# Row maxima for the softmax shift: block transpose on the Vector engine in place of the TensorE "max" jobs, with a four-part shift load

A Trainium2 kernel in raw Bass, reviewed for correctness before it was run.

## The reference

~~~python
import numpy as np
import jax
import jax.numpy as jnp
def _softmax(x, axis=-1):
    return jax.nn.softmax(x, axis=axis)
def _gelu(x):
    return jax.nn.gelu(x, approximate=True)
def _silu(x):
    return jax.nn.silu(x)
def _sigmoid(x):
    return jax.nn.sigmoid(x)
def _layernorm(x, axis=-1, eps=1e-05):
    m = jnp.mean(x, axis=axis, keepdims=True)
    v = jnp.var(x, axis=axis, keepdims=True)
    return (x - m) / jnp.sqrt(v + eps)
def _scatter_add(tgt, idx, src, axis=0):
    return tgt.at[idx].add(src)
def _segment_sum(src, seg, n):
    return jax.ops.segment_sum(src, seg, n)
kernel_name = 'mk_seq_postln_d1_jaxref_r8_02c4b4'
def setup_inputs(seed: int=0):
    np.random.seed(seed)
    _w = jnp.asarray
    def _L0_attn_setup():
        import jax, jax.numpy as jnp
        import numpy as np
        DIM = 128
        HEADS = 16
        DIM_HEAD = DIM // HEADS
        LATENT = DIM // 4
        SCALE = DIM_HEAD ** (-0.5)
        key = jax.random.key(seed)
        ks = jax.random.split(key, 8)
        B, S = (2, 256)
        init = lambda k, shape, fan_in: jax.random.normal(k, shape, jnp.float32) * fan_in ** (-0.5)
        return {'x': jax.random.normal(ks[0], (B, S, DIM), jnp.float32), 'Wq': init(ks[1], (DIM, DIM), DIM), 'bq': jnp.zeros((DIM,), jnp.float32), 'Wl': init(ks[2], (DIM, LATENT), DIM), 'bl': jnp.zeros((LATENT,), jnp.float32), 'Wk': init(ks[3], (LATENT, DIM), LATENT), 'bk': jnp.zeros((DIM,), jnp.float32), 'Wv': init(ks[4], (LATENT, DIM), LATENT), 'bv': jnp.zeros((DIM,), jnp.float32), 'Wo': init(ks[5], (DIM, DIM), DIM), 'bo': jnp.zeros((DIM,), jnp.float32)}
    _L0_attn_in = _L0_attn_setup()
    def _L0_ffn_setup():
        import jax, jax.numpy as jnp
        import numpy as np
        B, L, H, E, FF, C = (4, 256, 128, 8, 512, 2)
        key = jax.random.key(seed)
        ks = jax.random.split(key, 6)
        s = 0.02
        return {'x': jax.random.normal(ks[0], (B, L, H), dtype=jnp.float32), 'Wg': jax.random.normal(ks[1], (H, E), dtype=jnp.float32) * s, 'W1': jax.random.normal(ks[2], (E, H, FF), dtype=jnp.float32) * s, 'b1': jnp.zeros((E, FF), dtype=jnp.float32), 'W2': jax.random.normal(ks[3], (E, FF, H), dtype=jnp.float32) * s, 'b2': jnp.zeros((E, H), dtype=jnp.float32)}
    _L0_ffn_in = _L0_ffn_setup()
    _d = {'L0_attn_x': _L0_attn_in['x'], 'L0_attn_Wq': _L0_attn_in['Wq'], 'L0_attn_bq': _L0_attn_in['bq'], 'L0_attn_Wl': _L0_attn_in['Wl'], 'L0_attn_bl': _L0_attn_in['bl'], 'L0_attn_Wk': _L0_attn_in['Wk'], 'L0_attn_bk': _L0_attn_in['bk'], 'L0_attn_Wv': _L0_attn_in['Wv'], 'L0_attn_bv': _L0_attn_in['bv'], 'L0_attn_Wo': _L0_attn_in['Wo'], 'L0_attn_bo': _L0_attn_in['bo'], 'L0_ffn_Wg': _L0_ffn_in['Wg'], 'L0_ffn_W1': _L0_ffn_in['W1'], 'L0_ffn_b1': _L0_ffn_in['b1'], 'L0_ffn_W2': _L0_ffn_in['W2'], 'L0_ffn_b2': _L0_ffn_in['b2']}
    _x0 = _d['L0_attn_x']
    _d['L0_attn_x'] = jax.random.normal(jax.random.fold_in(jax.random.key(seed), 1), (16, 256, 128), dtype=_x0.dtype)
    del _x0
    return _d
def reference(L0_attn_x, L0_attn_Wq, L0_attn_bq, L0_attn_Wl, L0_attn_bl, L0_attn_Wk, L0_attn_bk, L0_attn_Wv, L0_attn_bv, L0_attn_Wo, L0_attn_bo, L0_ffn_Wg, L0_ffn_W1, L0_ffn_b1, L0_ffn_W2, L0_ffn_b2):
    def _L0_attn_ref(x, Wq, bq, Wl, bl, Wk, bk, Wv, bv, Wo, bo):
        import jax, jax.numpy as jnp
        import numpy as np
        DIM = 128
        HEADS = 16
        DIM_HEAD = DIM // HEADS
        LATENT = DIM // 4
        SCALE = DIM_HEAD ** (-0.5)
        B, S, D = x.shape
        H, Dh = (HEADS, DIM_HEAD)
        q = (x @ Wq + bq).reshape(B, S, H, Dh)
        latent = x @ Wl + bl
        k = (latent @ Wk + bk).reshape(B, S, H, Dh)
        v = (latent @ Wv + bv).reshape(B, S, H, Dh)
        scores = jnp.einsum('bihd,bjhd->bhij', q, k) * SCALE
        attn = jax.nn.softmax(scores, axis=-1)
        out = jnp.einsum('bhij,bjhd->bihd', attn, v).reshape(B, S, D)
        out = out @ Wo + bo
        return out
    def _L0_ffn_ref(x, Wg, W1, b1, W2, b2):
        import jax, jax.numpy as jnp
        import numpy as np
        B, L, H, E, FF, C = (4, 256, 128, 8, 512, 2)
        b, l, h = x.shape
        e = Wg.shape[1]
        n = b * l
        k = min(max(int(n * C / e), 1), n)
        xt = x.reshape(n, h)
        S = jax.nn.sigmoid(xt @ Wg).T
        G, I = jax.lax.top_k(S, k)
        ex = xt[I]
        hid = jax.nn.gelu(jnp.einsum('ekh,ehf->ekf', ex, W1) + b1[:, None, :], approximate=False)
        out = (jnp.einsum('ekf,efh->ekh', hid, W2) + b2[:, None, :]) * G[..., None]
        new_x = jnp.zeros_like(xt).at[I.reshape(-1)].add(out.reshape(-1, h))
        return new_x.reshape(b, l, h)
    x = L0_attn_x
    x = _layernorm(x + _L0_attn_ref(x, L0_attn_Wq, L0_attn_bq, L0_attn_Wl, L0_attn_bl, L0_attn_Wk, L0_attn_bk, L0_attn_Wv, L0_attn_bv, L0_attn_Wo, L0_attn_bo), axis=-1)
    x = _layernorm(x + _L0_ffn_ref(x, L0_ffn_Wg, L0_ffn_W1, L0_ffn_b1, L0_ffn_W2, L0_ffn_b2), axis=-1)
    return x
_drawn_inputs = setup_inputs
def setup_inputs(seed=0):
    import zlib
    import numpy as np
    out = dict(_drawn_inputs(seed))
    spreads = {'L0_attn_bq': (0.0, 0.436),
     'L0_attn_bl': (0.0, 0.1),
     'L0_attn_bk': (0.0, 0.8),
     'L0_attn_bv': (0.0, 0.1),
     'L0_attn_bo': (0.0, 0.1),
     'L0_ffn_b1': (0.0, 0.427),
     'L0_ffn_b2': (0.0, 0.1)}
    factors = {}
    for name, (base, spread) in spreads.items():
        noise = np.random.default_rng([zlib.crc32(name.encode()), seed]).standard_normal(out[name].shape)
        drawn = base * np.exp(spread * noise) if base else spread * noise
        out[name] = jnp.asarray(drawn.astype(out[name].dtype))
    for name, factor in factors.items():
        out[name] = (out[name] * factor).astype(out[name].dtype)
    return out
~~~

## The kernel before

This version passed the check below.

Parts that the change does not touch are left out, as marked.

~~~python
from contextlib import ExitStack
import concourse.bass as bass
from concourse import mybir
P = 128
ALU = mybir.AluOpType
ACT = mybir.ActivationFunctionType
AX = mybir.AxisListType.X
F32 = mybir.dt.float32
F32R = mybir.dt.float32r
BF16 = mybir.dt.bfloat16
F16 = mybir.dt.float16
I32 = mybir.dt.int32
U32 = mybir.dt.uint32
BATCHES, SEQ, D = 16, 256, 128
HEADS, DH, LATENT = 16, 8, 32
EXPERTS, FF = 8, 512
TOKENS = BATCHES * SEQ
CAPACITY = TOKENS * 2 // EXPERTS
TILES = TOKENS // P
PAIRS = BATCHES // 2
NPART = TILES * EXPERTS
SCALE = DH ** -0.5
EPS = 1e-5
NR = NG = 4
TERMS = 3
GATED = D + EXPERTS
CHUNKS = CAPACITY // P
SEARCH_STEPS = 12
FBLK = FF // P
SPARSE = EXPERTS - 1
DENSE = SPARSE
WINDOW = 3
SEARCH_UNITS, PRODUCT_UNITS = 3, (8, 6)
GROUPS = [(0, 2), (2, SPARSE - 2)]
HOT_TILES = [16, 4]
HOT_PARTS = [TILES // tiles for tiles in HOT_TILES]
EARLY_TURN = (1, 6)
BLOCKS = [[(0, 2)], [(2, 4), (6, SPARSE - 6)]]
TURN_CHUNK = 3
ID_BASE = TOKENS // 2
ALL_HEADS = BATCHES * HEADS
LEAD = 14
AFTER_PV = LEAD + HEADS + 2
PREP_AT = {"xT": -6, "k": -4, "q": -1, "v": 25, "xg": 18}
MAX_AT = 5
TAIL_AT = {"norm": 3, "oT": 6, "y": 10}
STATS_AT, RAW_AT = 12, 2
SLOTS, LOAD_X_AT = 3, 4
N_PERMS = 4 * 2
PREP_STEPS = 2 * HEADS
def schedule():
    at = {}
    for p in range(1, PAIRS):
        for job, step in PREP_AT.items():
            at.setdefault(PREP_STEPS * (p - 1) + (step if p > 1 else max(step, 0)), []).append((job, p))
    for m in range(BATCHES * NG):
        at.setdefault(NR * m + MAX_AT, []).append(("max", m))
    for b in range(BATCHES):
        for job, step in TAIL_AT.items():
            at.setdefault(HEADS * b + AFTER_PV + step, []).append((job, b))
    return at
JOBS_AT = schedule()
PROLOGUE = [(job, 0) for job in PREP_AT]
NUMBER = {job: n for n, job in enumerate(PROLOGUE + [job for step in sorted(JOBS_AT) for job in JOBS_AT[step]])}
STEPS = AFTER_PV + HEADS * (BATCHES - 1) + STATS_AT + 1
class Count:
# ... lines 67 to 73 left out
def post_ln_layer(nc, x, Wq, bq, Wl, bl, Wk, bk, Wv, bv, Wo, bo, Wg, W1, b1, W2, b2, out):
    with ExitStack() as ctx:
        def sb(name, shape, dt=F32):
            return ctx.enter_context(nc.sbuf_tensor(name, shape, dt))
        def psum(name, shape):
            return ctx.enter_context(nc.psum_tensor(name, shape, F32))
        def sem(name):
            return ctx.enter_context(nc.semaphore(name))
        q_split = nc.dram_tensor("q_split", [2, NR, 1 + TERMS, DH, NG, 2, SEQ], F32, kind="Internal").ap()
        k_split = nc.dram_tensor("k_split", [2, NR, 1 + TERMS, DH, NG, 2, SEQ], F32, kind="Internal").ap()
        x1_table = nc.dram_tensor("x1_table", [TOKENS, GATED], F32, kind="Internal").ap()
        summed = nc.dram_tensor("summed", [TOKENS, D], F32, kind="Internal").ap()
# ... lines 86 to 111 left out
        bv_col, wo_bv = sb("bv_col", [P, 1]), sb("wo_bv", [P, P])
        kq_full = sb("kq_full", [P, 2, 2 * SEQ])
        k_full, q_full = kq_full[:, 0], kq_full[:, 1]
        k_hi, k_lo = sb("k_hi", [P, 2 * SEQ], F32R), sb("k_lo", [P, 2 * SEQ], F32R)
        q_hi, q_lo = sb("q_hi", [P, 2 * SEQ], F32R), sb("q_lo", [P, 2 * SEQ], F32R)
        v_stage = sb("v_stage", [P, 4, D])
        v_ones = sb("v_ones", [P, 2, 2, HEADS, 32])
        q_stack = sb("q_stack", [P, SLOTS, NR, NG, SEQ], F32R)
        k_stack = sb("k_stack", [P, 2, NG, 2, SEQ], F32R)
        row_max = sb("row_max", [P, NG, 2 * NR])
        shift_t = sb("shift_t", [2 * NR, NG, P], F32R)
        probs = sb("probs", [P, 8, 2 * SEQ])
        oT_raw = sb("oT_raw", [P, 2, SEQ])
        den = sb("den", [P, 2 * HEADS])
        o_nat, oT = sb("o_nat", [P, 2, D]), sb("oT", [P, SEQ])
        stats = sb("stats", [P, TILES, 6])
        mean2, gap, square = sb("mean2", [P, TILES]), sb("gap", [P, TILES]), sb("square", [P, TILES])
        neg_mean = sb("neg_mean", [P, TILES])
        turned_w = sb("turned_w", [P, 2, P])
        xc_all = sb("xc_all", [P, TILES, D])
# ... lines 132 to 144 left out
        hi_done, k_hi_done, q_hi_done = sem("hi_done"), sem("k_hi_done"), sem("q_hi_done")
        k_cut, q_cut = sem("k_cut"), sem("q_cut")
        k_stored, q_stored = sem("k_stored"), sem("q_stored")
        q_in, k_in = [sem(f"q_in{i}") for i in range(SLOTS)], [sem(f"k_in{i}") for i in range(2)]
        shift_in = [sem(f"shift_in{i}") for i in range(NG)]
        first_full, first_free = sem("first_full"), sem("first_free")
        second_full, exp_done = sem("second_full"), sem("exp_done")
        v_ready, pv_done, o_copied = sem("v_ready"), sem("pv_done"), sem("o_copied")
        den_done, stats_done = sem("den_done"), sem("stats_done")
        indices_set, linked_step = sem("indices_set"), sem("linked_step")
        wg_summed, wg_centred = sem("wg_summed"), sem("wg_centred")
        w_turned, w_copied, g_made, g_kept = sem("w_turned"), sem("w_copied"), sem("g_made"), sem("g_kept")
        var_made, means_made = sem("var_made"), sem("means_made")
        lg = sb("lg", [P, TILES, EXPERTS])
        lgT = sb("lgT", [P, 2 * P])
        abs_col, abs_row, bound = sb("abs_col", [P, 1]), sb("abs_row", [1, 1]), sb("bound", [1, 1])
        bound_col = sb("bound_col", [P, 1])
        quarters, widths = sb("quarters", [P, SEARCH_STEPS + 1, 4]), sb("widths", [P, SEARCH_STEPS + 1, 4])
        thr, next_thr = sb("thr", [P, 4]), sb("next_thr", [P, 4])
# ... lines 164 to 231 left out
        SCATTERED = 16 * CHUNKS
        SPARSE_BLOCKS, DENSE_BLOCKS = 2 * SPARSE, TILES // 4 - WINDOW
# ... lines 234 to 240 left out
        def last_free(engine, job):
            if NUMBER[job] >= 2:
                engine.wait_ge(job_free[NUMBER[job] % 2], NUMBER[job] // 2)
        def made(engine, job):
            engine.wait_ge(job_full[NUMBER[job] % 2], NUMBER[job] // 2 + 1)
        def copied_out(engine, job):
            engine.wait_ge(job_free[NUMBER[job] % 2], NUMBER[job] // 2 + 1)
        x_tiled = x.rearrange("b (s p) d -> p (b s) d", p=P)
        summed_rows = summed.rearrange("(t p) d -> p t d", p=P)
        out_rows = out.rearrange("b (s p) d -> p (b s) d", p=P)
        N_WEIGHTS, N_LATE, N_EXPERTS, N_BLOCKS = 8, 3, 2, 3
        BY_DVE = 2
        QT = TILES // 4
        @block.sync
        def _(sp):
            sp.dma_start(rows[:, 0:4, 0:D], x_tiled[:, 0:4]).then_inc(x_in[0], 16)
            for dst, src in ((wl[:], Wl), (bl_col[0:LATENT], bl.unsqueeze(1)), (wk_nat[:], Wk),
                             (wv[LATENT:LATENT + 1], bv.unsqueeze(0))):
                sp.dma_start(dst, src).then_inc(weights_in, 16)
            def write_blocks(ring):
                block_of = lambda split, first, last: split[ring, :, 0, first:last].rearrange("r d g s i -> r (d g s i)")
                sp.dma_start(block_of(q_split, 0, DH), probs[0:NR * 2 * DH, 0:2]).then_inc(blocks_out[ring], 16)
                sp.dma_start(block_of(k_split, 1, DH), probs[0:NR * 2 * (DH - 1), 0:2]).then_inc(blocks_out[ring], 16)
                sp.dma_start(block_of(k_split, 0, 1), probs[0:NR * 2, 2:4]).then_inc(blocks_out[ring], 16)
            sp.wait_ge(zeros_set, 2)
            write_blocks(0)
            sp.dma_start(rows[:, 4:8, 0:D], x_tiled[:, 4:8]).then_inc(x_in[1], 16)
            late_loads = [(bo_all[:], bo.unsqueeze(0).to_broadcast([P, D])), (wo, Wo), (wg[:], Wg)]
            assert len(late_loads) == N_LATE
            for dst, src in late_loads:
                sp.dma_start(dst, src).then_inc(late_in, 16)
            def load_shift(m):
                b, r = divmod(m, NR)
                copied_out(sp, ("max", m))
                sp.dma_start(q_stack[32 * r:32 * r + 1, b % SLOTS, r].rearrange("p g i -> p (g i)").bitcast(F32),
                             shift_t[:, r].bitcast(F32)).then_inc(shift_in[r], 16)
            def load_w1(e, side):
                sp.dma_start(w1_buf[:, side], W1[e]).then_inc(w1_in[side], 16)
            def load_w2(e, side):
                sp.dma_start(w2_buf[:, side], W2[e].rearrange("(c f) h -> f c h", f=P)).then_inc(w2_in[side], 16)
            write_blocks(1)
            expert_loads = [(b2_all[:], b2.rearrange("e h -> (e h)").unsqueeze(0).to_broadcast([P, EXPERTS * D])),
                            (b1_rows[:], b1.rearrange("e (c f) -> (e c) f", f=P))]
            for m in range(BATCHES * NG):
                load_shift(m)
            for dst, src in expert_loads:
                sp.dma_start(dst, src).then_inc(experts_in, 16)
            for side in range(2):
                load_w1(side, side)
                load_w2(side, side)
            sp.wait_ge(v_ready, 2 * BATCHES)
            sp.dma_start(dense_w1, W1[DENSE]).then_inc(dense_w_in, 16)
            made(sp, ("v", PAIRS - 1))
            sp.dma_start(dense_w2, W2[DENSE].rearrange("(c f) h -> f c h", f=P)).then_inc(dense_w_in, 16)
            sp.wait_ge(rows_scaled, TILES)
            sp.dma_start(summed.rearrange("(t p) d -> p t d", p=P), rows[:, :, 0:D]).then_inc(sum_out, 16)
            sp.wait_ge(gates_made, 1)
            sp.dma_start(x1_table.rearrange("(t p) d -> p t d", p=P), rows[:]).then_inc(table_out, 16)
            for e in range(2, SPARSE):
                sp.wait_ge(up_full, 8 * (e - 1))
                load_w1(e, e % 2)
                sp.wait_ge(down_full, 2 * (e - 1))
                load_w2(e, e % 2)
            for e in range(SPARSE):
                sp.wait_ge(scattered[e], SCATTERED)
            for q in range(4):
                sp.dma_start(acc[:, q * QT:(q + 1) * QT], summed_rows[:, q * QT:(q + 1) * QT]).then_inc(f_in[q], 16)
            for q in range(4):
                sp.wait_ge(f_done, (QT - BY_DVE) * (q + 1))
                sp.wait_ge(f_done_too, BY_DVE * (q + 1))
                sp.dma_start(out_rows[:, q * QT:(q + 1) * QT], xc_all[:, q * QT:(q + 1) * QT]).then_inc(f_out, 16)
            sp.wait_ge(f_out, 64)
        @block.gpsimd
        def _(pool):
            g = nc.gpsimd
            g.memset(ident[:], 0.0).then_inc(hi_done, 1)
            pool.wait_ge(hi_done, 1)
            g.affine_select(out=ident[:], in_=ident[:], compare_op=ALU.not_equal, fill=1.0, base=0,
                            pattern=[[-1, P]], channel_multiplier=1).then_inc(consts_set, 1)
            g.memset(ones[:], 1.0).then_inc(consts_set, 1)
            g.memset(eps_col[:], EPS).then_inc(consts_set, 1)
            g.memset(probs[:, 0:2], 0.0).then_inc(zeros_set, 1)
            g.memset(probs[0:4 * NR, 2:4], 1.0).then_inc(zeros_set, 1)
            g.memset(v_ones[:], 0.0).then_inc(hi_done, 1)
            pool.wait_ge(hi_done, 2)
            for i in range(2):
                at = i * (DH + 1) + DH
                ins = g.memset(v_ones[:, :, :, i::2, at:at + 1], 1.0)
            ins.then_inc(consts_set, 1)
            def split(p):
                for job, full, hi, lo_, hi_sem, cut_sem, stored, dram, hi_terms in (
                        ("k", k_full, k_hi, k_lo, k_hi_done, k_cut, k_stored, k_split, (1, 3)),
# ... lines 333 to 344 left out
                    if p >= 2 and job == "q":
                        for b in (2 * p - 4, 2 * p - 3):
                            pool.wait_ge(q_in[b % SLOTS], 16 * NR * (b // SLOTS + 1))
                    for t in hi_terms:
                        g.dma_start(dram[p % 2, :, t].rearrange("r d g s i -> r (d g s i)"),
# ... lines 350 to 361 left out
            def load_q(b):
                if b == 2:
                    pool.wait_ge(padding_set, SLOTS)
                if b >= SLOTS:
                    pool.wait_ge(second_full, HEADS * (b - SLOTS + 1))
                pool.wait_ge(q_stored, 16 * TERMS * (b // 2 + 1))
                for r in range(NR):
                    g.dma_start(q_stack[32 * r:32 * r + 32, b % SLOTS, r].bitcast(F32),
                                q_split[b // 2 % 2, r, :, :, :, b % 2].rearrange("t d g i -> (t d) g i")
                                ).then_inc(q_in[b % SLOTS], 16)
            def copy_v(b):
                side = b % 2
                if b >= 2:
                    pool.wait_ge(pv_done, NG * (b - 1))
                src = v_stage[:, 2 * side:2 * side + 2].rearrange("p j (h d) -> p j h d", h=HEADS)
                for i in range(2):
                    at = i * (DH + 1)
                    g.tensor_copy(v_ones[:, side, :, i::2, at:at + DH], src[:, :, i::2]).then_inc(v_ready, 1)
            def add_bias(p):
                these = rows[:, 4 * p:4 * p + 4, 0:D]
# ... lines 382 to 419 left out
            for part in range(HOT_PARTS[0]):
                ts = slice(part * HOT_TILES[0], (part + 1) * HOT_TILES[0])
                pool.wait_ge(hot_b_made, part + 1)
                ids = token_id[:, ts].unsqueeze(2).unsqueeze(3).to_broadcast([P, HOT_TILES[0], GROUPS[0][1], 32])
                g.tensor_tensor(hot_b[0][:, ts], hot_b[0][:, ts], ids, ALU.mult).then_inc(hot_id_made[0], 1)
            every, halves = range(CHUNKS), (range(CHUNKS // 2), range(CHUNKS // 2, CHUNKS))
            def gather(e, chunks=every):
# ... lines 427 to 434 left out
            def scatter(e, chunks=every):
                if e:
                    pool.wait_ge(scattered[e - 1], SCATTERED)
                for c in chunks:
                    pool.wait_ge(y_made, CHUNKS * e + c + 1)
                    g.indirect_dma_start(summed, bass.IndirectOffsetOnAxis(ap=index[:, e, c:c + 1], axis=0),
                                         y_out[:, e % 2, c], None, compute_op=ALU.add).then_inc(scattered[e], 16)
            pool.wait_ge(found, 1)
            pool.wait_ge(table_out, 16)
# ... lines 444 to 463 left out
        def _(act):
# ... lines 465 to 468 left out
            def evacuate(job, n):
# ... lines 470 to 484 left out
                else:
                    ins = s.copy(oT[:], bank[:, 0:SEQ])
                ins.then_inc(job_free[NUMBER[(job, n)] % 2], 1)
            act.wait_ge(consts_set, 3)
            s.activation(warm[:], eps_col[:, 0:1], ACT.Exp).then_inc(warmed, 1)
# ... lines 490 to 494 left out
            for step in range(STEPS):
# ... lines 496 to 502 left out
                if k == 0 and 1 <= b <= BATCHES:
                    act.wait_ge(pv_done, NG * b)
                    if b >= 2:
                        made(act, ("norm", b - 2))
# ... lines 507 to 512 left out
                if r == 0 and m >= 2:
                    act.wait_ge(pv_done, m - 1)
                s.activation(probs[:, NR * (m % 2) + r], ps_second[:, head % 2], ACT.Exp, scale=SCALE).then_inc(exp_done, 1)
            act.wait_ge(var_made, 1)
            s.activation(rstd[:], var_all[:], ACT.Sqrt, bias=eps_col[:, 0:1], scale=1.0 / D).then_inc(var_rooted, 1)
# ... lines 518 to 540 left out
            for part in range(HOT_PARTS[1]):
                act.wait_ge(hot_b_made, HOT_PARTS[0] + part + 1)
                for t in range(part * HOT_TILES[1], (part + 1) * HOT_TILES[1]):
                    flat = hot_b[1][:, t].rearrange("p e s -> p (e s)")
                    ins = s.activation(flat, flat, ACT.Copy, scale=token_id[:, t:t + 1])
                ins.then_inc(hot_id_made[1], 1)
            def gelu(blk, fs):
                for f in fs:
# ... lines 549 to 582 left out
        def _(pe):
            t_ = nc.tensor
            pe.wait_ge(consts_set, 2)
            def run_job(job, n):
# ... lines 587 to 592 left out
                elif job == "k":
                    copied_out(pe, ("xT", n))
                    mm = t_.matmul(bank, wk_x, xT[:], start=True, stop=True)
                elif job == "q":
                    mm = t_.matmul(bank, wq[:], xT[:], start=True, stop=True)
                elif job == "v":
                    for c in range(4):
                        o = bank[:, c * D:(c + 1) * D]
                        mm = t_.matmul(o, xT[:, c * P:(c + 1) * P], wv_x, start=True, stop=True)
                elif job == "max":
                    pe.wait_ge(first_free, NR * (n + 1))
                    mm = t_.transpose(bank[0:2 * NR, 0:P], row_max[:, n % NG], ident[:])
                elif job == "norm":
                    pe.wait_ge(o_copied, n + 1)
                    for i in range(2):
                        for slot_ in range(2):
                            mm = t_.transpose(bank[:, (2 * i + slot_) * P:(2 * i + slot_ + 1) * P],
                                              oT_raw[:, slot_, i * P:(i + 1) * P], ident[:])
                elif job == "oT":
                    copied_out(pe, ("norm", n))
                    for i in range(2):
# ... lines 614 to 624 left out
            def first_pass(u):
# ... lines 626 to 628 left out
                if head == 0:
                    if b < 2:
                        pe.wait_ge(k_half_in[b], 16)
                    elif side == 0:
                        pe.wait_ge(k_in[ring], 16 * ((b + 2) // 4))
                    pe.wait_ge(q_in[b % SLOTS], 16 * NR * (b // SLOTS + 1))
                if u >= 3:
                    pe.wait_ge(first_free, u - 2)
                for i in range(2):
                    mm = t_.matmul(ps_first[:, u % 3, i * SEQ:(i + 1) * SEQ], q_stack[:, b % SLOTS, r, gg, i * P:(i + 1) * P],
                                   k_stack[:, ring, gg, side], start=True, stop=True)
                mm.then_inc(first_full, 1)
            def second_pass(u):
                b, head = divmod(u, HEADS)
                r, gg = divmod(head, NG)
                ring, side = b // 2 % 2, b % 2
                if gg == 0:
                    pe.wait_ge(shift_in[r], 16 * (b + 1))
                if u == 0:
                    pe.wait_ge(g_kept, 1)
                if u >= 2:
                    pe.wait_ge(exp_done, u - 1)
                for j in range(2):
                    mm = t_.matmul(ps_second[:, u % 2, j * SEQ:(j + 1) * SEQ], k_stack[:, ring, gg, side, j * P:(j + 1) * P],
                                   q_stack[:, b % SLOTS, r, gg], start=True, stop=True)
                mm.then_inc(second_full, 1)
            def pv(m):
                b, r = divmod(m, NR)
                pe.wait_ge(exp_done, NG * (m + 1))
                if r == 0:
                    pe.wait_ge(v_ready, 2 * (b + 1))
# ... lines 660 to 669 left out
            pe.wait_ge(weights_in, 16 * N_WEIGHTS)
            t_.transpose(ps_second[0:LATENT, 1, 0:P], wl[:], ident[:]).then_inc(wl_turned, 1)
            pe.wait_ge(perm_done, N_PERMS)
            pe.wait_ge(latent_one, 1)
# ... lines 674 to 688 left out
            pe.wait_ge(bo_ready, 1)
            t_.transpose(ps_second[:, 0, P:2 * P], bo_all[:], ident[:]).then_inc(w_turned, 1)
            pe.wait_ge(wg_centred, 1)
            run_job("xg", 0)
# ... lines 693 to 709 left out
            t_.transpose(ps_second[:, 0, 0:EXPERTS * FBLK], b1_rows[:],
                         ident[0:EXPERTS * FBLK, 0:EXPERTS * FBLK]).then_inc(tensor_step, 1)
            pe.wait_ge(lg_made, 1)
            for i in range(2):
# ... lines 714 to 716 left out
            pe.wait_ge(vector_step, stepped.next())
            t_.transpose(ps_pv[0:1, 0, 0:P], abs_col[:], ident[:]).then_inc(tensor_step, 1)
            pe.wait_ge(vector_step, stepped.next())
            t_.matmul(ps_a[:, 0:1], ones[0:1, :], bound[:], start=True, stop=True).then_inc(tensor_step, 1)
# ... lines 721 to 749 left out
            FIRST_UNITS, UNITS = 2 * FBLK, 4 * FBLK + 1
# ... lines 751 to 887 left out
                if blk < SPARSE_BLOCKS:
                    up(blk, (0, 1))
                if blk % 2 and blk < 2 * DENSE_BLOCKS:
                    dense_turn(blk // 2)
                down(blk - 1)
        @block.vector
        def _(dve):
            v = nc.vector
            v.memset(bl_col[LATENT:LATENT + 1], 1.0).then_inc(latent_one, 1)
            v.memset(q_stack[:, 0].bitcast(F32), 0.0).then_inc(padding_set, 1)
            dve.wait_ge(weights_in, 16 * N_WEIGHTS)
            for nat, perm in ((wq_nat[:], wq[:]), (wk_nat[:], wk[:]), (bias_rows[:, 0], bias_perm[:, 0]),
                              (bias_rows[:, 1], bias_perm[:, 1])):
                for slot_ in range(2):
                    half = slice(slot_ * D // 2, (slot_ + 1) * D // 2)
                    v.tensor_copy(perm[:, half].rearrange("p (h d g) -> p h d g", h=2, d=DH),
                                  nat[:, half].rearrange("p (g h d) -> p h d g", g=NG, h=2)).then_inc(perm_done, 1)
            dve.wait_ge(wl_turned, 1)
            v.tensor_copy(wlT[:], ps_second[0:LATENT, 1, 0:P]).then_inc(wl_copied, 1)
# ... lines 907 to 911 left out
            v.tensor_copy(fused[:].rearrange("p a b -> p (a b)"), ps_second[:, 0, 0:2 * P]).then_inc(fused_copied, 1)
            dve.wait_ge(bias_out, 2)
            dve.wait_ge(late_in, 16 * N_LATE)
            v.tensor_scalar(wo_bv[:], wo, bv_col[:, 0:1], None, ALU.mult).then_inc(wo_scaled, 1)
            dve.wait_ge(bo_summed, 1)
            v.tensor_tensor(bo_all[:], bo_all[:], ps_pv[:, 1, 0:D], ALU.add).then_inc(bo_ready, 1)
            def take_maxima(u):
                m, r = divmod(u, NR)
                dve.wait_ge(first_full, u + 1)
                if r == 0 and m >= NG:
                    made(dve, ("max", m - NG))
                v.tensor_reduce(row_max[:, m % NG, 2 * r:2 * r + 2], ps_first[:, u % 3].rearrange("p (i j) -> p i j", i=2),
                                AX, ALU.max).then_inc(first_free, 1)
            def evacuate(job, n):
                if job not in ("max", "norm", "y", "xg"):
                    return
                made(dve, (job, n))
                bank = bank_of((job, n))
                if job == "max":
                    if n >= NG:
                        dve.wait_ge(shift_in[n % NG], 16 * (n // NG))
                    ins = v.tensor_scalar(shift_t[:, n % NG], bank[0:2 * NR, 0:P], -1.0, None, ALU.mult)
                elif job == "norm":
                    raw = bank.rearrange("p (x c) -> p x c", c=32)[:, :, 0:2 * (DH + 1)].rearrange("p x (h c) -> p x h c", h=2)
                    dens = den[:].rearrange("p (x h) -> p x h", h=2)
                    v.reciprocal(dens.unsqueeze(3), raw[:, :, :, DH:DH + 1]).then_inc(den_done, 1)
                    dve.wait_ge(den_done, n + 1)
                    if n:
                        made(dve, ("oT", n - 1))
                    ins = v.tensor_tensor(o_nat[:].rearrange("p i (y h d) -> p (i y) h d", h=2, d=DH), raw[:, :, :, 0:DH],
                                          dens.unsqueeze(3).to_broadcast([P, 2 * DH, 2, DH]), ALU.mult)
                elif job == "y":
                    dve.wait_ge(rows_biased, n // 2 + 1)
                    copied_out(dve, ("xg", n // 2))
                    both = bank[:, 0:2 * GATED].rearrange("p (i d) -> p i d", i=2)
                    v.tensor_tensor(xc_all[:, 2 * n:2 * n + 2], both[:, :, 0:D], rows[:, 2 * n:2 * n + 2, 0:D], ALU.add)
                    ins = v.tensor_tensor(logits[:, 2 * n:2 * n + 2], both[:, :, D:GATED], logits[:, 2 * n:2 * n + 2], ALU.add)
                else:
                    ins = v.tensor_tensor(logits[:, 4 * n:4 * n + 4], bank[:, 0:4 * EXPERTS].rearrange("p (c e) -> p c e", c=4),
                                          bo_g[:].unsqueeze(1).to_broadcast([P, 4, EXPERTS]), ALU.add)
                ins.then_inc(job_free[NUMBER[(job, n)] % 2], 1)
            def take_stats(b):
                copied_out(dve, ("y", b))
                for i in range(2):
                    v.bn_stats(stats[:, 2 * b + i], xc_all[:, 2 * b + i]).then_inc(stats_done, 1)
            dve.wait_ge(wg_summed, 1)
            v.scalar_tensor_tensor(out=wgc[:], in0=ps_second[:, 1, 0:EXPERTS], scalar=-1.0 / D, in1=wg[:],
                                   op0=ALU.mult, op1=ALU.add).then_inc(wg_centred, 1)
            dve.wait_ge(w_turned, 1)
            v.tensor_copy(turned_w[:].rearrange("p a b -> p (a b)"), ps_second[:, 0, 0:2 * P]).then_inc(w_copied, 1)
            dve.wait_ge(g_made, 1)
# ... lines 963 to 972 left out
            v.tensor_copy(token_id[:], token_i[:])
            v.tensor_scalar(part_i[:, 0:1], part_i[:, 0:1], EXPERTS - 1, None, ALU.bitwise_and).then_inc(linked_step, 1)
            dve.wait_ge(linked_step, linked.next())
            v.tensor_scalar(part_i[:, 1:2], part_i[:, 1:2], 3, None, ALU.arith_shift_right).then_inc(linked_step, 1)
            dve.wait_ge(linked_step, linked.next())
            v.tensor_copy(part_f[:], part_i[:]).then_inc(linked_step, 1)
            dve.wait_ge(linked_step, linked.next())
            v.tensor_scalar(same_e[:], col_i[:, 0], part_f[:, 0:1], None, ALU.is_equal).then_inc(linked_step, 1)
            dve.wait_ge(linked_step, linked.next())
            v.tensor_copy(same_eb[:], same_e[:]).then_inc(linked_step, 1)
            dve.wait_ge(linked_step, linked.next())
            v.scalar_tensor_tensor(out=before_b[:], in0=col_i[:, 1], scalar=part_f[:, 1:2], in1=same_e[:],
                                   op0=ALU.is_gt, op1=ALU.mult).then_inc(linked_step, 1)
            dve.wait_ge(linked_step, linked.next())
            for slot_ in range(1, SLOTS):
                v.memset(q_stack[:, slot_].bitcast(F32), 0.0).then_inc(padding_set, 1)
            for step in range(STEPS):
                for job, n in JOBS_AT.get(step, []):
                    evacuate(job, n)
                if step < ALL_HEADS:
                    take_maxima(step)
                b, k = divmod(step - AFTER_PV - STATS_AT, HEADS)
                if k == 0 and 0 <= b < BATCHES:
                    take_stats(b)
            read = Count()
            dve.wait_ge(stats_done, TILES)
            v.tensor_tensor(gap[:].unsqueeze(2), stats[:, :, 1:2], stats[:, :, 4:5], ALU.subtract)
            v.tensor_tensor(var_all[:].unsqueeze(2), stats[:, :, 2:3], stats[:, :, 5:6], ALU.add).then_inc(linked_step, 1)
            dve.wait_ge(linked_step, linked.next())
            v.scalar_tensor_tensor(out=square[:], in0=gap[:], scalar=D / 4, in1=gap[:], op0=ALU.mult,
                                   op1=ALU.mult).then_inc(linked_step, 1)
            dve.wait_ge(linked_step, linked.next())
            v.tensor_tensor(var_all[:], var_all[:], square[:], ALU.add).then_inc(var_made, 1)
            v.tensor_tensor(mean2[:].unsqueeze(2), stats[:, :, 1:2], stats[:, :, 4:5], ALU.add).then_inc(linked_step, 1)
            dve.wait_ge(linked_step, linked.next())
            dve.wait_ge(var_rooted, 1)
            v.reciprocal(rstd[:], rstd[:]).then_inc(rstd_made, 1)
            dve.wait_ge(rstd_made, 1)
            v.scalar_tensor_tensor(out=neg_mean[:], in0=mean2[:], scalar=-0.5, in1=rstd[:], op0=ALU.mult,
                                   op1=ALU.mult).then_inc(means_made, 1)
            v.tensor_tensor(lg[:], logits[:], rstd[:].unsqueeze(2).to_broadcast([P, TILES, EXPERTS]),
                            ALU.mult).then_inc(lg_made, 1)
            dve.wait_ge(lg_made, 1)
            dve.wait_ge(tensor_step, read.next())
# ... lines 1017 to 1019 left out
            dve.wait_ge(linked_step, linked.next())
            v.tensor_reduce(abs_col[:], lgT[:], AX, ALU.max, apply_absolute_value=True).then_inc(vector_step, 1)
            dve.wait_ge(vector_step, sent.next())
            dve.wait_ge(tensor_step, read.next())
            v.tensor_reduce(abs_row[:], ps_pv[0:1, 0, 0:P], AX, ALU.max).then_inc(linked_step, 1)
            dve.wait_ge(linked_step, linked.next())
            v.tensor_scalar(bound[:].bitcast(I32), abs_row[:].bitcast(I32), 0x7F800000, None,
                            ALU.bitwise_and).then_inc(linked_step, 1)
            dve.wait_ge(linked_step, linked.next())
            v.tensor_scalar(bound[:], bound[:], 2.0, 2.0 ** -100, ALU.mult, ALU.max).then_inc(vector_step, 1)
            dve.wait_ge(vector_step, sent.next())
            dve.wait_ge(tensor_step, read.next())
            v.tensor_copy(bound_col[:], ps_a[:, 0:1]).then_inc(linked_step, 1)
            dve.wait_ge(linked_step, linked.next())
            v.tensor_scalar(widths[:], quarters[:], bound_col[:, 0:1], None, ALU.mult).then_inc(linked_step, 1)
            dve.wait_ge(linked_step, linked.next())
            v.tensor_scalar(thr[:], widths[:, 0], bound_col[:, 0:1], None, ALU.subtract).then_inc(linked_step, 1)
            dve.wait_ge(linked_step, linked.next())
            for n in range(SEARCH_STEPS):
# ... lines 1039 to 1046 left out
                v.scalar_tensor_tensor(out=thr[:], in0=widths[:, n, 1:2].to_broadcast([P, 4]), scalar=n_above[:, 0:1],
                                       in1=next_thr[:], op0=ALU.mult, op1=ALU.add).then_inc(linked_step, 1)
                dve.wait_ge(linked_step, linked.next())
            v.scalar_tensor_tensor(out=hi_col[:], in0=widths[:, SEARCH_STEPS, 1:2], scalar=4.0, in1=thr[:, 0:1],
                                   op0=ALU.mult, op1=ALU.add).then_inc(linked_step, 1)
            dve.wait_ge(linked_step, linked.next())
            v.tensor_scalar(lo_hi[:, 0], ident[:, 0:EXPERTS], thr[:, 0:1], None, ALU.mult).then_inc(linked_step, 1)
            dve.wait_ge(linked_step, linked.next())
            v.tensor_scalar(lo_hi[:, 1], ident[:, 0:EXPERTS], hi_col[:, 0:1], None, ALU.mult).then_inc(vector_step, 1)
            dve.wait_ge(vector_step, sent.next())
            dve.wait_ge(tensor_step, read.next())
            v.tensor_copy(bounds[:].rearrange("p a e -> p (a e)"), ps_a[:, 0:2 * EXPERTS]).then_inc(linked_step, 1)
            dve.wait_ge(linked_step, linked.next())
            wide = [P, TILES, EXPERTS]
            v.tensor_tensor(gt[:], lg[:], bounds[:, 1].unsqueeze(1).to_broadcast(wide), ALU.is_ge).then_inc(linked_step, 1)
            dve.wait_ge(linked_step, linked.next())
            with nc.allow_low_precision("counts up to 32 are exact in bfloat16"):
                v.tensor_reduce(gt_sum[:], gt[:].rearrange("p t e -> p e t"), AX, ALU.add).then_inc(vector_step, 1)
                dve.wait_ge(vector_step, sent.next())
            v.tensor_tensor(ge[:], lg[:], bounds[:, 0].unsqueeze(1).to_broadcast(wide), ALU.is_ge).then_inc(linked_step, 1)
            dve.wait_ge(linked_step, linked.next())
            dve.wait_ge(tensor_step, read.next())
# ... lines 1069 to 1076 left out
            ranks = ps_a[:, 0:NPART].rearrange("p (t e) -> p t e", e=EXPERTS)
            v.tensor_tensor(rank[:], ranks, gt_all[:].unsqueeze(1).to_broadcast(wide), ALU.add).then_inc(linked_step, 1)
            dve.wait_ge(linked_step, linked.next())
            v.scalar_tensor_tensor(out=ge[:], in0=rank[:], scalar=CAPACITY - 0.5, in1=tie[:],
                                   op0=ALU.is_lt, op1=ALU.mult).then_inc(linked_step, 1)
            dve.wait_ge(linked_step, linked.next())
            v.tensor_tensor(sel[:], gt[:], ge[:], ALU.add).then_inc(vector_step, 1)
            dve.wait_ge(vector_step, sent.next())
            v.tensor_scalar(off_slot[:], sel[:].rearrange("p t e -> p (t e)"), float(TOKENS), -float(TOKENS),
                            ALU.mult, ALU.add).then_inc(linked_step, 1)
            dve.wait_ge(linked_step, linked.next())
            dve.wait_ge(tensor_step, read.next())
# ... lines 1089 to 1093 left out
            for group, (first, n) in enumerate(GROUPS):
                these = slot[:].rearrange("p (t e) -> p t e", e=EXPERTS)[:, :, first:first + n]
                v.tensor_scalar(slot_a[group][:], these, 5, None, ALU.arith_shift_right).then_inc(linked_step, 1)
                dve.wait_ge(linked_step, linked.next())
                v.tensor_scalar(slot_b[group][:], these, 31, None, ALU.bitwise_and).then_inc(linked_step, 1)
                dve.wait_ge(linked_step, linked.next())
            def one_hot(group, part):
# ... lines 1101 to 1214 left out
_INS = ['L0_attn_x', 'L0_attn_Wq', 'L0_attn_bq', 'L0_attn_Wl', 'L0_attn_bl', 'L0_attn_Wk', 'L0_attn_bk',
        'L0_attn_Wv', 'L0_attn_bv', 'L0_attn_Wo', 'L0_attn_bo', 'L0_ffn_Wg', 'L0_ffn_W1', 'L0_ffn_b1',
        'L0_ffn_W2', 'L0_ffn_b2']
def kernel(**inputs):
# ... lines 1219 to 1224 left out
    for name in _INS:
        a = _np.ascontiguousarray(inputs[name])
        arrays[f"in_{name}"] = a
        args.append(nc.dram_tensor(f"in_{name}", a.shape, _mybir.dt.from_np(a.dtype), kind="ExternalInput").ap())
    out = nc.dram_tensor("out", (BATCHES, SEQ, D), F32, kind="ExternalOutput").ap()
# ... lines 1230 to 1232 left out
~~~

## The change

The softmax shift is each query's maximum from the first score pass, laid along one row of `q_stack`. The change takes the turn from column to row off TensorE and its two shared PSUM banks: the Vector engine gathers four heads' maxima in a 32-column buffer and transposes it in 32×32 blocks. Four small DMAs per group then place the quarters in the row. The sign moves into the constant row of `k_split`, now -1, so the maxima need no negation.

~~~diff
--- before.py
+++ after.py
@@ -41,9 +41,8 @@
 ALL_HEADS = BATCHES * HEADS
 LEAD = 14
 AFTER_PV = LEAD + HEADS + 2
 PREP_AT = {"xT": -6, "k": -4, "q": -1, "v": 25, "xg": 18}
-MAX_AT = 5
 TAIL_AT = {"norm": 3, "oT": 6, "y": 10}
 STATS_AT, RAW_AT = 12, 2
 SLOTS, LOAD_X_AT = 3, 4
 N_PERMS = 4 * 2
@@ -52,10 +51,8 @@
     at = {}
     for p in range(1, PAIRS):
         for job, step in PREP_AT.items():
             at.setdefault(PREP_STEPS * (p - 1) + (step if p > 1 else max(step, 0)), []).append((job, p))
-    for m in range(BATCHES * NG):
-        at.setdefault(NR * m + MAX_AT, []).append(("max", m))
     for b in range(BATCHES):
         for job, step in TAIL_AT.items():
             at.setdefault(HEADS * b + AFTER_PV + step, []).append((job, b))
     return at
@@ -117,10 +114,10 @@
         v_stage = sb("v_stage", [P, 4, D])
         v_ones = sb("v_ones", [P, 2, 2, HEADS, 32])
         q_stack = sb("q_stack", [P, SLOTS, NR, NG, SEQ], F32R)
         k_stack = sb("k_stack", [P, 2, NG, 2, SEQ], F32R)
-        row_max = sb("row_max", [P, NG, 2 * NR])
-        shift_t = sb("shift_t", [2 * NR, NG, P], F32R)
+        row_max = sb("row_max", [P, 2, 2 * NG, NR])
+        shift_t = sb("shift_t", [P, NR, 32])
         probs = sb("probs", [P, 8, 2 * SEQ])
         oT_raw = sb("oT_raw", [P, 2, SEQ])
         den = sb("den", [P, 2 * HEADS])
         o_nat, oT = sb("o_nat", [P, 2, D]), sb("oT", [P, SEQ])
@@ -150,8 +147,9 @@
         first_full, first_free = sem("first_full"), sem("first_free")
         second_full, exp_done = sem("second_full"), sem("exp_done")
         v_ready, pv_done, o_copied = sem("v_ready"), sem("pv_done"), sem("o_copied")
         den_done, stats_done = sem("den_done"), sem("stats_done")
+        maxima_turned, maxima_cleared = sem("maxima_turned"), sem("maxima_cleared")
         indices_set, linked_step = sem("indices_set"), sem("linked_step")
         wg_summed, wg_centred = sem("wg_summed"), sem("wg_centred")
         w_turned, w_copied, g_made, g_kept = sem("w_turned"), sem("w_copied"), sem("g_made"), sem("g_kept")
         var_made, means_made = sem("var_made"), sem("means_made")
@@ -270,11 +268,13 @@
             for dst, src in late_loads:
                 sp.dma_start(dst, src).then_inc(late_in, 16)
             def load_shift(m):
                 b, r = divmod(m, NR)
-                copied_out(sp, ("max", m))
-                sp.dma_start(q_stack[32 * r:32 * r + 1, b % SLOTS, r].rearrange("p g i -> p (g i)").bitcast(F32),
-                             shift_t[:, r].bitcast(F32)).then_inc(shift_in[r], 16)
+                sp.wait_ge(maxima_turned, m + 1)
+                row = q_stack[32 * r:32 * r + 1, b % SLOTS, r].rearrange("p g i -> p (g i)").bitcast(F32)
+                row = row.rearrange("p (c q x) -> p c q x", q=4, x=32)
+                for q in range(4):
+                    sp.dma_start(row[:, :, q], shift_t[32 * q + r:32 * q + 32:NR, r]).then_inc(shift_in[r], 16)
             def load_w1(e, side):
                 sp.dma_start(w1_buf[:, side], W1[e]).then_inc(w1_in[side], 16)
             def load_w2(e, side):
                 sp.dma_start(w2_buf[:, side], W2[e].rearrange("(c f) h -> f c h", f=P)).then_inc(w2_in[side], 16)
@@ -319,9 +319,9 @@
                             pattern=[[-1, P]], channel_multiplier=1).then_inc(consts_set, 1)
             g.memset(ones[:], 1.0).then_inc(consts_set, 1)
             g.memset(eps_col[:], EPS).then_inc(consts_set, 1)
             g.memset(probs[:, 0:2], 0.0).then_inc(zeros_set, 1)
-            g.memset(probs[0:4 * NR, 2:4], 1.0).then_inc(zeros_set, 1)
+            g.memset(probs[0:4 * NR, 2:4], -1.0).then_inc(zeros_set, 1)
             g.memset(v_ones[:], 0.0).then_inc(hi_done, 1)
             pool.wait_ge(hi_done, 2)
             for i in range(2):
                 at = i * (DH + 1) + DH
@@ -598,11 +598,8 @@
                 elif job == "v":
                     for c in range(4):
                         o = bank[:, c * D:(c + 1) * D]
                         mm = t_.matmul(o, xT[:, c * P:(c + 1) * P], wv_x, start=True, stop=True)
-                elif job == "max":
-                    pe.wait_ge(first_free, NR * (n + 1))
-                    mm = t_.transpose(bank[0:2 * NR, 0:P], row_max[:, n % NG], ident[:])
                 elif job == "norm":
                     pe.wait_ge(o_copied, n + 1)
                     for i in range(2):
                         for slot_ in range(2):
@@ -642,9 +639,9 @@
                 b, head = divmod(u, HEADS)
                 r, gg = divmod(head, NG)
                 ring, side = b // 2 % 2, b % 2
                 if gg == 0:
-                    pe.wait_ge(shift_in[r], 16 * (b + 1))
+                    pe.wait_ge(shift_in[r], 4 * 16 * (b + 1))
                 if u == 0:
                     pe.wait_ge(g_kept, 1)
                 if u >= 2:
                     pe.wait_ge(exp_done, u - 1)
@@ -893,8 +890,10 @@
         @block.vector
         def _(dve):
             v = nc.vector
             v.memset(bl_col[LATENT:LATENT + 1], 1.0).then_inc(latent_one, 1)
+            v.memset(row_max[:], 0.0).then_inc(maxima_cleared, 1)
+            dve.wait_ge(maxima_cleared, 1)
             v.memset(q_stack[:, 0].bitcast(F32), 0.0).then_inc(padding_set, 1)
             dve.wait_ge(weights_in, 16 * N_WEIGHTS)
             for nat, perm in ((wq_nat[:], wq[:]), (wk_nat[:], wk[:]), (bias_rows[:, 0], bias_perm[:, 0]),
                               (bias_rows[:, 1], bias_perm[:, 1])):
@@ -917,22 +916,18 @@
             v.tensor_tensor(bo_all[:], bo_all[:], ps_pv[:, 1, 0:D], ALU.add).then_inc(bo_ready, 1)
             def take_maxima(u):
                 m, r = divmod(u, NR)
                 dve.wait_ge(first_full, u + 1)
-                if r == 0 and m >= NG:
-                    made(dve, ("max", m - NG))
-                v.tensor_reduce(row_max[:, m % NG, 2 * r:2 * r + 2], ps_first[:, u % 3].rearrange("p (i j) -> p i j", i=2),
+                if r == 0 and m >= 2:
+                    dve.wait_ge(maxima_turned, m - 1)
+                v.tensor_reduce(row_max[:, m % 2, 2 * r:2 * r + 2, m % NR].unsqueeze(2), ps_first[:, u % 3].rearrange("p (i j) -> p i j", i=2),
                                 AX, ALU.max).then_inc(first_free, 1)
             def evacuate(job, n):
-                if job not in ("max", "norm", "y", "xg"):
+                if job not in ("norm", "y", "xg"):
                     return
                 made(dve, (job, n))
                 bank = bank_of((job, n))
-                if job == "max":
-                    if n >= NG:
-                        dve.wait_ge(shift_in[n % NG], 16 * (n // NG))
-                    ins = v.tensor_scalar(shift_t[:, n % NG], bank[0:2 * NR, 0:P], -1.0, None, ALU.mult)
-                elif job == "norm":
+                if job == "norm":
                     raw = bank.rearrange("p (x c) -> p x c", c=32)[:, :, 0:2 * (DH + 1)].rearrange("p x (h c) -> p x h c", h=2)
                     dens = den[:].rearrange("p (x h) -> p x h", h=2)
                     v.reciprocal(dens.unsqueeze(3), raw[:, :, :, DH:DH + 1]).then_inc(den_done, 1)
                     dve.wait_ge(den_done, n + 1)
@@ -949,8 +944,13 @@
                 else:
                     ins = v.tensor_tensor(logits[:, 4 * n:4 * n + 4], bank[:, 0:4 * EXPERTS].rearrange("p (c e) -> p c e", c=4),
                                           bo_g[:].unsqueeze(1).to_broadcast([P, 4, EXPERTS]), ALU.add)
                 ins.then_inc(job_free[NUMBER[(job, n)] % 2], 1)
+            def turn_maxima(m):
+                dve.wait_ge(first_free, NG * (m + 1))
+                if m >= NR:
+                    dve.wait_ge(shift_in[m % NR], 4 * 16 * (m // NR))
+                v.transpose(shift_t[:, m % NR], row_max[:, m % 2].rearrange("p c s -> p (c s)")).then_inc(maxima_turned, 1)
             def take_stats(b):
                 copied_out(dve, ("y", b))
                 for i in range(2):
                     v.bn_stats(stats[:, 2 * b + i], xc_all[:, 2 * b + i]).then_inc(stats_done, 1)
@@ -990,8 +990,10 @@
                 for job, n in JOBS_AT.get(step, []):
                     evacuate(job, n)
                 if step < ALL_HEADS:
                     take_maxima(step)
+                    if step % NG == NG - 1:
+                        turn_maxima(step // NG)
                 b, k = divmod(step - AFTER_PV - STATS_AT, HEADS)
                 if k == 0 and 0 <= b < BATCHES:
                     take_stats(b)
             read = Count()
~~~

## The check

The check is the build for the chip, then a run in the instruction-level simulator with its race detector on. The run must end, and the outputs must be finite and agree with the reference within bounds. The ways it can end:

A. it passes
B. a data race: two accesses to the same memory (SBUF, PSUM or DRAM) that nothing orders, a PSUM bank conflict among them
C. a semaphore race: a wait that different increments can meet, or an increment or clear that is not ordered with a wait and can change what the wait sees
D. deadlock or hang: instructions wait on each other for ever, whether the build finds the cycle, the simulator stops, or the run times out
E. NaN or inf turns up in an output or on the way
F. wrong values: finite, but they differ from the reference by more than the check allows
G. a read of memory that was never written or still holds another tile's data, or an access out of bounds
H. the build refuses the kernel: no space, an operand or instruction that the hardware rules do not allow, or a check of the builder such as low-precision accumulation
I. the chip stops the program with an error

## The review, before the run

**Layout.** `take_maxima` writes column `c*NR + s`, with c = 2·gg + i and s = m % NR. Per the Trainium skill's VectorE page, the transpose turns each 32×32 block on its own. So `shift_t[32q + 4c + s, r, x]` is the maximum for query 128·i + 32·q + x. The slice `32*q + r:32*q + 32:NR` gives c = 0..7, which is eight partitions for every r from 0 to 3. The target `row[:, :, q]` is position 128c + 32q + x, equal to 256·gg + 128·i + 32q + x, which is the (g, i) order of `q_stack`. Both sides hold 256 elements.

**Sign.** Row 0 of `q_stack` holds zeros in the first pass (`load_q` reloads them), so -1 in k adds nothing there. In the second pass the score becomes q·k - max. `shift_t` is now F32 instead of F32R. Any rounding of the shift inside the matmul is the same for every key of a query, so it cancels in the softmax.

**`row_max`, two sides.** A transpose reads all 32 columns, and two of the four s columns on a side are never written. `v.memset(row_max[:], 0.0)` with its wait covers them. Before the transpose, `first_free >= NG*(m+1)` covers the four reductions. Reuse at m waits `maxima_turned >= m-1`, so turn m-2 is complete. Safe.

**`shift_t`, four slots.** SP waits `maxima_turned >= m+1`. Turn m waits `shift_in >= 64*(m//NR)`, which is all four DMAs of group m-4. Safe.

**`shift_in`.** Each group adds 4·16 = 64. TensorE waits 64·(b+1) and DVE waits 64·b. The next 64 on one semaphore are issued only after DVE has seen the previous total, so no wait can be met by a partial mix. The final value is 1024.

**`q_stack` row.** The DMA comes after the first-pass reads of that r through `first_full`, `first_free` and `maxima_turned`. The second pass waits for it. The slot's reload still waits on `second_full`. Other r use other free addresses.

**Job renumbering.** Dropping 64 jobs loosens many of the `last_free` waits, so orderings that came for free need checking.
- A steady 32-step period now reads norm, oT, y, xg, norm, oT, v, xT', y, k', q'.
- `xT` overwrite: ACT evacuates v before xT', so it has waited for v's matmuls. xg is two jobs before that oT, so TensorE waited for its release first. For pair 1, ACT's own wait for xT' covers xg's matmuls, which TensorE issued earlier.
- `oT` overwrite: between y and the next oT there is always a TensorE wait on y's release, either at the job two later or at that oT itself. The tail without preparation jobs also holds.
- `o_nat` and `oT_raw` keep explicit waits. `job_free` increments of one parity stay chained.
- The last y was number 151 and is now 87, so its bank is unchanged.

**Deadlock.** Group m turns at step 4m+3 and is needed from step 4m+14. DVE waits only for a load issued four groups earlier, and SP needs only that earlier turn. No cycle.

**Space.** `shift_t` falls from 2 KiB to 512 B per partition, and `row_max` grows by 128 B.

**Build.** The reduction output is `[P, 2, 1]`, a keep-dim form like `abs_col`. The transpose is `[128, 32]` fp32 with both dimensions multiples of 32. Mismatched DMA shapes with equal counts were already used. SP and DVE no longer name a "max" job in the code shown.

**Least trust.** The source slice `shift_t[32*q + r:32*q + 32:NR, r]` steps four partitions. The skill's SBUF page demands a one-row step only of compute operands. Its DMA page says the partition comes from dim 0, and here the stepped dim is dim 0, with 32 contiguous elements behind it. It should be accepted. For r > 0 the stop is not a whole number of steps from the start, but the existing `i::2` with i = 1 already relies on rounding up.

Chances: A 82%, B 4%, C 2%, D 2%, E 1%, F 3%, G 1%, H 5%, I 0%.

Forecast: A

## The result

The version passed the check. It also gave the right result on a Trainium2 chip.

## An earlier try

An earlier version of this change failed with a data race:

~~~text
RaceCondition: Single-core race (core 0)
WRITE(row_max) without proper synchronization with prior op READ(row_max) which is DVE instruction #90, but this WRITE is only synchronized with DVE instructions through #89.
Prior Instruction I-6016 : DVE StreamTranspose wait:S[first_free]>=4 out=[dt.float32@shift_t_set:[[128, 128], [1, 32]]] in=[dt.float32@row_max_set:[[32, 128], [1, 32]]]  update:S[maxima_turned]++1
Current Instruction I-6018 : DVE TensorReduce wait:S[first_full]>=5 out=[dt.float32@row_max_set+1:[[32, 128], [4, 2]]] in=[dt.float32@banks_set+512:[[4096, 128], [256, 2], [1, 256]]] op=AluOpType.max axis=AxisListType.X  update:S[first_free]++1
~~~

From that version to this one:

~~~diff
--- before.py
+++ after.py
@@ -109,19 +109,19 @@
         bv_col, wo_bv = sb("bv_col", [P, 1]), sb("wo_bv", [P, P])
         kq_full = sb("kq_full", [P, 2, 2 * SEQ])
         k_full, q_full = kq_full[:, 0], kq_full[:, 1]
         k_hi, k_lo = sb("k_hi", [P, 2 * SEQ], F32R), sb("k_lo", [P, 2 * SEQ], F32R)
         q_hi, q_lo = sb("q_hi", [P, 2 * SEQ], F32R), sb("q_lo", [P, 2 * SEQ], F32R)
         v_stage = sb("v_stage", [P, 4, D])
         v_ones = sb("v_ones", [P, 2, 2, HEADS, 32])
         q_stack = sb("q_stack", [P, SLOTS, NR, NG, SEQ], F32R)
         k_stack = sb("k_stack", [P, 2, NG, 2, SEQ], F32R)
-        row_max = sb("row_max", [P, 2 * NG, NR])
+        row_max = sb("row_max", [P, 2, 2 * NG, NR])
         shift_t = sb("shift_t", [P, NR, 32])
         probs = sb("probs", [P, 8, 2 * SEQ])
         oT_raw = sb("oT_raw", [P, 2, SEQ])
         den = sb("den", [P, 2 * HEADS])
         o_nat, oT = sb("o_nat", [P, 2, D]), sb("oT", [P, SEQ])
         stats = sb("stats", [P, TILES, 6])
         mean2, gap, square = sb("mean2", [P, TILES]), sb("gap", [P, TILES]), sb("square", [P, TILES])
         neg_mean = sb("neg_mean", [P, TILES])
         turned_w = sb("turned_w", [P, 2, P])
@@ -911,19 +911,21 @@
             v.tensor_copy(fused[:].rearrange("p a b -> p (a b)"), ps_second[:, 0, 0:2 * P]).then_inc(fused_copied, 1)
             dve.wait_ge(bias_out, 2)
             dve.wait_ge(late_in, 16 * N_LATE)
             v.tensor_scalar(wo_bv[:], wo, bv_col[:, 0:1], None, ALU.mult).then_inc(wo_scaled, 1)
             dve.wait_ge(bo_summed, 1)
             v.tensor_tensor(bo_all[:], bo_all[:], ps_pv[:, 1, 0:D], ALU.add).then_inc(bo_ready, 1)
             def take_maxima(u):
                 m, r = divmod(u, NR)
                 dve.wait_ge(first_full, u + 1)
-                v.tensor_reduce(row_max[:, 2 * r:2 * r + 2, m % NR].unsqueeze(2), ps_first[:, u % 3].rearrange("p (i j) -> p i j", i=2),
+                if r == 0 and m >= 2:
+                    dve.wait_ge(maxima_turned, m - 1)
+                v.tensor_reduce(row_max[:, m % 2, 2 * r:2 * r + 2, m % NR].unsqueeze(2), ps_first[:, u % 3].rearrange("p (i j) -> p i j", i=2),
                                 AX, ALU.max).then_inc(first_free, 1)
             def evacuate(job, n):
                 if job not in ("norm", "y", "xg"):
                     return
                 made(dve, (job, n))
                 bank = bank_of((job, n))
                 if job == "norm":
                     raw = bank.rearrange("p (x c) -> p x c", c=32)[:, :, 0:2 * (DH + 1)].rearrange("p x (h c) -> p x h c", h=2)
                     dens = den[:].rearrange("p (x h) -> p x h", h=2)
@@ -941,19 +943,19 @@
                     ins = v.tensor_tensor(logits[:, 2 * n:2 * n + 2], both[:, :, D:GATED], logits[:, 2 * n:2 * n + 2], ALU.add)
                 else:
                     ins = v.tensor_tensor(logits[:, 4 * n:4 * n + 4], bank[:, 0:4 * EXPERTS].rearrange("p (c e) -> p c e", c=4),
                                           bo_g[:].unsqueeze(1).to_broadcast([P, 4, EXPERTS]), ALU.add)
                 ins.then_inc(job_free[NUMBER[(job, n)] % 2], 1)
             def turn_maxima(m):
                 dve.wait_ge(first_free, NG * (m + 1))
                 if m >= NR:
                     dve.wait_ge(shift_in[m % NR], 4 * 16 * (m // NR))
-                v.transpose(shift_t[:, m % NR], row_max[:].rearrange("p c s -> p (c s)")).then_inc(maxima_turned, 1)
+                v.transpose(shift_t[:, m % NR], row_max[:, m % 2].rearrange("p c s -> p (c s)")).then_inc(maxima_turned, 1)
             def take_stats(b):
                 copied_out(dve, ("y", b))
                 for i in range(2):
                     v.bn_stats(stats[:, 2 * b + i], xc_all[:, 2 * b + i]).then_inc(stats_done, 1)
             dve.wait_ge(wg_summed, 1)
             v.scalar_tensor_tensor(out=wgc[:], in0=ps_second[:, 1, 0:EXPERTS], scalar=-1.0 / D, in1=wg[:],
                                    op0=ALU.mult, op1=ALU.add).then_inc(wg_centred, 1)
             dve.wait_ge(w_turned, 1)
             v.tensor_copy(turned_w[:].rearrange("p a b -> p (a b)"), ps_second[:, 0, 0:2 * P]).then_inc(w_copied, 1)
~~~

## Which parts matter

Each of these was run through the same check:

- the change without its part at lines 897 to 926 (from `v.memset(q_stack[:, 0].bitcast(F32), 0.0).then_inc(padding_set, 1)`) of the kernel before: was refused by the build ("AssertionError: tensor_reduce output free size mismatch: expected 2 elements per partition for axis=X, but output has 8 elements. Input shape: (128, 2, 256), output shape: (128, 2, 4) /   line 1230, in kernel: post_ln_layer(nc, *args, out) /   line 890, in post_ln_layer: @block.vector")
- the change without its part at lines 930 to 994 (from `if job == "max":`) of the kernel before: deadlocked ("DeadlockException: Deadlock detected! / simulate(): machine quiescent with 33 timeline(s) still parked — deadlock: /   core 0 I-1276: parked on SemWait { wait: SyncWait { sync_type: semaphore, id: 154, ant_name: Some("second_full"), wait_mode: sem_ge_imm, wait_value: Some(1), wait_reg: None }, receive_overhead_ns: 8 }")

## Why

**Reuse of `row_max`.** This is the riskiest place, and the earlier try decides it. There `row_max` had one side. The prior instruction waits `first_free>=4`, so it is `turn_maxima(0)`. The current one waits `first_full>=5`, so it is `take_maxima(4)`, the first reduction of group 1. On the Vector engine the transpose comes first in code order and the reduction after it, yet the detector refuses the write: it "is only synchronized with DVE instructions through #89", and the transpose is #90. The two touch different s columns in meaning, but the transpose reads all 32.

In this version group m writes side `m % 2`, so group 1 no longer touches what turn 0 reads. Group m writes that side again only after `dve.wait_ge(maxima_turned, m - 1)`, which needs turns 0 to m-2. With m = 2 the wait is for 1, which is turn 0.

The two sides and the wait came in together. The words "through #89" suggest that waiting for one Vector instruction also covers the ones before it. If so, turn 1's wait `first_free >= 8` already covers turn 0. Two sides without the wait, and one side with a wait, were both not run.

**Turn after the reductions.** `dve.wait_ge(first_free, NG * (m + 1))` asks for 4 at m = 0 and 256 at m = 63, exactly the reductions issued so far.

**Reuse of `shift_t`.** SP reads slot r after `maxima_turned >= m + 1`. Turn m overwrites it after `shift_in[m % NR] >= 4 * 16 * (m // NR)`, so all four loads of group m-4 have landed. A wait left at 16 per group could be met while parts of the quarters were still in flight; not run.

**`shift_in` against TensorE.** Four loads add 64 per group, and `second_pass` waits `4 * 16 * (b + 1)`. The next 64 on the same semaphore start only after turn m+4, which has itself waited for the earlier total.

**The chain is needed.** With lines 930 to 994 left out, `turn_maxima` does not exist and nothing raises `maxima_turned`. In code order, SP's first `load_shift(0)` waits for 1. `second_pass(0)` on TensorE waits `shift_in[0] >= 64` before its matmuls raise `second_full`. A later reader is parked on `second_full` at 1, as the message shows. This is a missing increment and not a cycle. With the part present, turn 0 comes at step 3 and waits only for four reductions.

**Shape of the reduction.** With lines 897 to 926 left out, the old slice `row_max[:, m % NG, 2 * r:2 * r + 2]` of the new tensor is `(128, 2, 4)`, eight elements where two are expected. The new index with `m % NR` and `unsqueeze(2)` gives `[P, 2, 1]`.

**Values.** Partition 32q + 4c + s of slot r holds the maxima for positions 128c + 32q + x, and the slice picks s = r. The sign sits in `g.memset(probs[0:4 * NR, 2:4], -1.0)`. Leaving it at 1.0 would add the maximum instead of subtracting it; not run. The passing check says little about layout or sign: a shift that is the same for every key of a query cancels in the softmax, so a finite wrong shift can still give the right values as long as `exp` stays in range. Both rest on the index arithmetic.

**Not settled.** The memset of `row_max` was left out only together with the reduction's change, and the build stopped first. Its need follows from the code: the transpose reads s columns that a side never writes. No run shown isolates the job renumbering.

## On a chip

This version also gave the right result on a Trainium2 chip. Because a shift common to all keys of a query cancels in the softmax, that result does not by itself show that the block layout of the transpose, the partition-stepped load or the sign is right there. One run cannot show every timing. The ordering rests on the waits in the code, and the Trainium skill's page "VectorE: DVE Perf Modes" says that program order on that engine alone does not make a read after a write safe.

## The review in hindsight

The forecast was right. The step nearest to the earlier failure is "Reuse at m waits `maxima_turned >= m-1`, so turn m-2 is complete": it treats a write after a read on one engine as something that needs ordering, and the earlier try failed at exactly that place. The `shift_in` step also holds. It checked that the next 64 increments cannot start before the previous total is seen, which is what four loads on one semaphore require.

The ranking was less good. The least trust went to the DMA source slice, which passed, while the reuse of `row_max` got one sentence and no trip worked out. Counting turn 0 at step 3 against the reduction at step 4 would have shown why the second side exists. The review also did not ask whether the explicit wait or the second side carries the order; no run shown separates them.

The job renumbering was worked through in detail and counted correctly, from 151 to 87 for the last `y`. Part of it rests on ScalarE and TensorE lines left out above.

## What to carry to other kernels

When a reduction and a transpose on the same engine share a buffer, check what orders the next write against the transpose's read. A second side only moves that question to the group that returns to the same side. Program order did not satisfy the race detector in the earlier try. Take the extent of a read from the whole operand and not from the columns that are used later. When a handoff moves to a new semaphore, check that its increment is really issued on the new path: with the turn left out, the whole pipeline stopped.
